# A change to a kernel

A Trainium2 kernel in raw Bass. Each change is traced through the code before it is run; then its result is given, and at the end why.

## The inputs

From the reference program:

~~~python
kernel_name = 'mk_seq_preln_d1_jaxref_r4_f01435'
_drawn_inputs = setup_inputs
def setup_inputs(seed: int=0):
    np.random.seed(seed)
    _w = jnp.asarray
    def _L0_attn_setup():
        import jax, jax.numpy as jnp
        import numpy as np
        BLOCK_H = 32
        BLOCK_W = 32
        N_FEAT = 1024
        K_FEAT = 1024
        key = jax.random.key(seed)
        k1, k2, k3 = jax.random.split(key, 3)
        data = jax.random.normal(k1, (4, 256, K_FEAT), dtype=jnp.float32)
        weight = jax.random.normal(k2, (N_FEAT, K_FEAT), dtype=jnp.float32) * 0.02
        nb, kb = (N_FEAT // BLOCK_H, K_FEAT // BLOCK_W)
        block_pattern = jax.random.randint(k3, (nb, kb), 0, 2, dtype=jnp.int32)
        mask = jnp.repeat(jnp.repeat(block_pattern, BLOCK_H, axis=0), BLOCK_W, axis=1)
        return {'data': data, 'weight': weight, 'mask': mask}
    _L0_attn_in = _L0_attn_setup()
    def _L0_ffn_setup():
        import jax, jax.numpy as jnp
        import numpy as np
        TOP_K = 2
        key = jax.random.key(seed)
        k0, k1, k2 = jax.random.split(key, 3)
        B, S, D, H, E = (4, 512, 1024, 1024, 8)
        sc = 1.0 / np.sqrt(D).astype(np.float32)
        x = jax.random.normal(k0, (B, S, D), dtype=jnp.float32)
        W_gate = jax.random.normal(k1, (D, E), dtype=jnp.float32) * sc
        b_gate = jnp.zeros((E,), dtype=jnp.float32)
        W_e = jax.random.normal(k2, (E, D, H), dtype=jnp.float32) * sc
        b_e = jnp.zeros((E, H), dtype=jnp.float32)
        return {'x': x, 'W_gate': W_gate, 'b_gate': b_gate, 'W_e': W_e, 'b_e': b_e}
    _L0_ffn_in = _L0_ffn_setup()
    _d = {'L0_attn_data': _L0_attn_in['data'], 'L0_attn_weight': _L0_attn_in['weight'], 'L0_attn_mask': _L0_attn_in['mask'], 'L0_ffn_W_gate': _L0_ffn_in['W_gate'], 'L0_ffn_b_gate': _L0_ffn_in['b_gate'], 'L0_ffn_W_e': _L0_ffn_in['W_e'], 'L0_ffn_b_e': _L0_ffn_in['b_e']}
    _x0 = _d['L0_attn_data']
    _d['L0_attn_data'] = jax.random.normal(jax.random.fold_in(jax.random.key(seed), 1), (4, 512, 1024), dtype=_x0.dtype)
    del _x0
    return _d
def setup_inputs(seed=0):
    import zlib
    import numpy as np
    out = dict(_drawn_inputs(seed))
    spreads = {'L0_ffn_b_gate': (0.0, 0.1), 'L0_ffn_b_e': (0.0, 0.1)}
    factors = {}
    for name, (base, spread) in spreads.items():
        noise = np.random.default_rng([zlib.crc32(name.encode()), seed]).standard_normal(out[name].shape)
        drawn = base * np.exp(spread * noise) if base else spread * noise
        out[name] = jnp.asarray(drawn.astype(out[name].dtype))
    for name, factor in factors.items():
        out[name] = (out[name] * factor).astype(out[name].dtype)
    return out
~~~

## The kernel

This version passes the check below. Parts that the changes do not touch are left out, as marked.

~~~python
from contextlib import ExitStack
import concourse.bass as bass
from concourse import mybir
F32 = mybir.dt.float32
F32R = mybir.dt.float32r
F16 = mybir.dt.float16
BF16 = mybir.dt.bfloat16
I32 = mybir.dt.int32
U16 = mybir.dt.uint16
ALU = mybir.AluOpType
ACT = mybir.ActivationFunctionType
AX = mybir.AxisListType
P = 128
EPS = 1e-5
TOP_K = 2
HI, LO = 0, 1
PASSES = [(HI, HI), (HI, LO), (LO, HI)]
# ... lines 18 to 21 left out
def build(nc, data, weight, w_gate, b_gate, w_e, b_e, data_t, weight_t, mask_blocks, out):
    N_TOK, D = data.shape
    N_EXP, _, H = w_e.shape
    KT = D // P
    NB = N_TOK // P
    HALF = 512
    NH = H // HALF
    NT = D // P
    SUB = 32
    NSUB = D // SUB
    JB = N_TOK // P
# ... lines 33 to 37 left out
    FIRST = 4
# ... lines 39 to 41 left out
    SURE = N_BLOCKS - 3
    FEW = 16
    assert (SNAP + 1) * P * TOP_K >= EARLY * P * N_EXP and SNAP < NB - 3
    assert TAIL < SURE and N_EXP % 2 == 0 and JB == 2 * N_EXP
    assert D == 1024 and H == D and weight.shape == (D, D) and NC == P and N_EXP == 8
    HD = D // 2
    N_QUART = 4
    QUARTER = D // N_QUART
# ... lines 50 to 55 stand in the diff
        x2_planes = nc.dram_tensor("x2_planes", (N_TOK, 2 * D), U16, kind="Internal").ap()
        cursor = [(nc.sbuf_base + 63) // 64 * 64]
        def at(name, shape, dt, offset):
            return nc.alloc_sbuf_tensor_at(name, shape, dt, offset=offset)
        def sb(name, shape, dt):
            size = 1
            for s in shape[1:]:
                size *= s
            size *= 2 if dt == F16 else 4
            t = at(name, shape, dt, cursor[0])
            cursor[0] += (size + 31) // 32 * 32
            return t
# ... lines 68 to 70 left out
        w_stage = at("w_stage", [P, NT, D], F32, slot_base)
# ... lines 72 to 74 left out
        wT = at("wT", [P, 2, KT, DG], F32R, slot_base + slot_bytes)
        cursor[0] += 2 * KT * GC * 4
        w3 = at("w3", [P, 3, KT, H], BF16, slot_base)
        raw_offset = cursor[0]
        raw = sb("raw", [P, 2, H], F32)
        bias_offset = cursor[0]
        planes = [at("planes_even", [P, 2, D], U16, raw_offset), at("planes_odd", [P, 2, D], U16, bias_offset + H * 4)]
        bias_slot = sb("bias_slot", [P, 2, H], F32)
        xb = sb("xb", [P, 2, D], F32)
        xr_offset = cursor[0]
        xr = sb("xr", [P, 2, D], F32)
# ... lines 86 to 92 stand in the diff
        tri = sb("tri", [P, P], F16)
        ones16 = sb("ones16", [P, P], F16)
# ... lines 95 to 105 left out
        diagonal = sb("diagonal", [P, NSUB], F32)
        fold = diagonal[:, 0:2 * N_EXP]
        off_group = sb("off_group", [P, P // SUB], F32)
        block_sum = sb("block_sum", [P, KT], F32)
        row_sum = sb("row_sum", [P, NT], F32)
# ... lines 111 to 119 stand in the diff
        foldedT = sb("foldedT", [P, QUARTER], F32)
        blocks_k = sb("blocks_k", [P, KT, NSUB], BF16)
        blocks_n = sb("blocks_n", [P, KT, P // SUB], F16)
# ... lines 123 to 131 left out
        cursor[0] = end
# ... lines 133 to 184 left out
        place = sb("place", [P, 1], F32)
# ... lines 186 to 188 left out
        end, cursor[0] = cursor[0], xr_offset
# ... lines 190 to 232 left out
        def rows_of(b, cols=slice(0, D)):
            return (rows_a[:, cols], rows_b[:, cols], x2[:, 0, cols], x2[:, 1, cols])[ring_of(b)]
        def resid(t, cols=slice(0, D)):
            if t < FIRST:
                return w_stage[:, 2 + t, cols]
            return (xr[:, 0, cols], x2T[:].rearrange("p k t -> p (k t)")[:, cols], xr[:, 1, cols])[t % 3]
# ... lines 239 to 249 stand in the diff
            return ctx.enter_context(nc.psum_tensor(name, shape, dt))
        psT = ps("psT", [P, 2, KT, P])
        psOG = ps("psOG", [P, NH + 1, HALF])
        psO = psOG[:, 0:NH, :]
        psG = psOG[:, NH, :]
        psS = ps("psS", [P, HALF])
        psN = psS[:, 0:2 * N_EXP].rearrange("p (a e) -> p a e", e=N_EXP)
        psF = psS[:, 0:QUARTER]
        psU = psG[:, 256:512]
        def psB(c):
            at_col = 256 + NSUB * (c // 2)
            return (psG, psS)[c % 2][:, at_col:at_col + NSUB]
# ... lines 262 to 265 left out
        def acc(t, n):
            if t >= FIRST and n == 1:
                return sides
            if t in (1, 2):
                return psT[:, t - 1, n * KT // 2:(n + 1) * KT // 2, :].rearrange("p k t -> p (k t)")
            return psO[:, n, :]
# ... lines 272 to 278 left out
        psL4 = psT[:, 1, KT // 2, 0:2 * N_EXP * FIRST].rearrange("p (t a) -> p t a", t=FIRST)
        psQ = psT[:, 1, 0, :]
        def sem(name):
            return ctx.enter_context(nc.semaphore(name))
        def even_odd(name):
            return [sem(name + "_even"), sem(name + "_odd")]
        s_first, s_const, s_vconst = sem("s_first"), sem("s_const"), sem("s_vconst")
        s_wg, s_bg = sem("s_wg"), sem("s_bg")
        s_spare = sem("s_spare")
        s_w = [sem(f"s_w{r}") for r in range(NT)]
        s_m = [sem(f"s_m{r}") for r in range(NT)]
        l_x, l_raw, l_bias = (even_odd(n) for n in ("l_x", "l_raw", "l_bias"))
        l_x0 = [sem(f"l_x0_{t}") for t in range(FIRST + 2)]
        l_xr0 = [sem(f"l_xr0_{t}") for t in range(FIRST)]
        l_x1f = sem("l_x1f")
        s_r = [sem(f"s_r{r}") for r in range(NT)]
        l_xr, l_x1 = ([sem(f"{n}_{i}") for i in range(3)] for n in ("l_xr", "l_x1"))
        l_w0 = [sem(f"l_w0_{kt}") for kt in range(KT)]
        l_x2, l_add = (even_odd(n) for n in ("l_x2", "l_add"))
        l_gather = [sem(f"l_gather{i}") for i in range(3)]
        l_planes_in = even_odd("l_planes_in")
        c_sum, c_blocks, c_blocks_n, c_wlo = sem("c_sum"), sem("c_blocks"), sem("c_blocks_n"), sem("c_wlo")
        c_spread, c_spread_n, c_repeat = sem("c_spread"), sem("c_spread_n"), sem("c_repeat")
        c_masked, c_whi, c_rows = sem("c_masked"), sem("c_whi"), sem("c_rows")
# ... lines 303 to 308 stand in the diff
        c_prep, c_part, c_fold, c_gw = sem("c_prep"), sem("c_part"), sem("c_fold"), sem("c_gw")
        c_fold_out, c_unfold = sem("c_fold_out"), sem("c_unfold")
        c_gate, c_gated, c_logit = sem("c_gate"), sem("c_gated"), sem("c_logit")
        c_gate_hi, c_gate_lo, c_open, c_zero = sem("c_gate_hi"), sem("c_gate_lo"), sem("c_open"), sem("c_zero")
        c_top, c_pos, c_hot, c_ids, c_queue = sem("c_top"), sem("c_pos"), sem("c_hot"), sem("c_ids"), sem("c_queue")
        c_tab_d, c_tab_p = sem("c_tab_d"), sem("c_tab_p")
        c_hi0, c_lo0, c_split = sem("c_hi0"), sem("c_lo0"), sem("c_split")
        c_turn, c_rhi, c_rlo, c_half = sem("c_turn"), sem("c_rhi"), sem("c_rlo"), sem("c_half")
        c_out, c_seed, c_bits = sem("c_out"), sem("c_seed"), sem("c_bits")
        c_first, c_pick = sem("c_first"), sem("c_pick")
        c_pace = sem("c_pace")
        l_tail = [sem(f"l_tail{i}") for i in range(N_BLOCKS - SURE)]
        c_w3, c_x3 = sem("c_w3"), sem("c_x3")
# ... lines 322 to 349 left out
        def landed(b):
# ... lines 351 to 362 left out
        assert [b for b in range(TAIL) if by_dma(b)] == list(range(5, 5 + 2 * N_TURNS, 2))
# ... lines 364 to 367 left out
        def x_side(t):
            return psT[:, 0, :, :] if t == NB else raw_t(t).rearrange("p (k t) -> p k t", t=P)
# ... lines 370 to 374 left out
        PAIR = NT // NH
# ... lines 376 to 383 stand in the diff
                elif t >= 8:
                    eng.wait_ge(c_xlo, t - 1)
                landed = l_x0[t] if t < FIRST + 2 else l_x[t % 2]
                eng.dma_start(raw_t(t), data_t[t]).then_inc(landed, 16)
            def load_rows(t):
                if t < FIRST:
                    eng.wait_ge(c_wlo, 3 + t)
# ... lines 391 to 393 left out
                landed = l_xr0[t] if t < FIRST else l_xr[t % 3]
                eng.dma_start(resid(t), data[t * P:(t + 1) * P, :]).then_inc(landed, 16)
            def load_mask(c):
                eng.dma_start(mask_stage[:, c, :], mask_blocks[c * P:(c + 1) * P, :]).then_inc(s_m[c], 16)
            def load_wt(c):
                eng.dma_start(w_stage[:, c, :], weight_t[c * P:(c + 1) * P, :]).then_inc(s_w[c], 16)
            def load_w(r):
                eng.wait_ge(c_sum, r + 1)
                eng.dma_start(row_stage[:, r, :], weight[r * P:(r + 1) * P, :]).then_inc(s_r[r], 16)
# ... lines 403 to 410 left out
                eng.dma_start(x2_rows[t * P:(t + 1) * P, :], x2[:, t % 2, :]).then_inc(l_x2[t % 2], 16)
# ... lines 412 to 430 stand in the diff
            load_rows(3)
            load_x(4)
            eng.dma_start(bg[:], b_gate.partition_broadcast(P)).then_inc(s_bg, 16)
            load_rows(4)
            load_x(5)
# ... lines 436 to 449 left out
            def expert_of(place):
                return eng.value_load(expert_at[0:1, place:place + 1], min_val=0, max_val=N_EXP - 1)
# ... lines 452 to 457 stand in the diff
                if FIRST + 3 <= i + 1 < NB:
# ... lines 459 to 503 left out
        def _(eng):
            def one_pass(i, psum, p, moving, seeded=False):
                a, b = PASSES[i]
                for kt in range(KT):
                    last = eng.matmul(psum, xT[:, p, a, kt, :], moving(b, kt), start=(i == 0 and kt == 0 and not seeded),
                                      stop=(i == len(PASSES) - 1 and kt == KT - 1), skip_group_check=seeded)
                return last
            def products(psum, p, moving, seeded=False):
                for i in range(len(PASSES)):
                    last = one_pass(i, psum, p, moving, seeded)
                return last
            def w_half(n):
                return lambda part, kt: wT[:, part, kt, n * HALF:(n + 1) * HALF]
            def spread_k(c):
                eng.wait_ge(c_blocks, c + 1)
# ... lines 519 to 530 stand in the diff
                last.then_inc(c_spread_n, 1)
# ... lines 532 to 547 stand in the diff
                chunk(1, c, t)
            def sides_pass(i, p):
                part_x, part_w = PASSES[i]
                for kt in range(KT):
                    done = i == len(PASSES) - 1 and kt == KT - 1
                    eng.matmul(psO[:, 1, 0:SIDE], xT[:, p, part_x, kt, :], wT[:, part_w, kt, HALF:HALF + SIDE],
                               start=False, stop=done, skip_group_check=True)
                    last = eng.matmul(psR, xT[:, p, part_x, kt, :], wT[:, part_w, kt, HALF + SIDE:DG],
# ... lines 556 to 560 left out
            def project_pass(t, n, i):
                if n == 0 and i == 0:
                    eng.wait_ge(c_xhi, t + 1)
                if n == 0 and i == 2:
                    eng.wait_ge(c_xlo, t + 1)
                if i == 0 and t == FIRST - 1:
                    eng.wait_ge(c_res, n + 1)
                if i == 0 and t >= FIRST:
                    eng.wait_ge(c_sown, NH * (t - FIRST) + n + 1)
                if i == 0 and t >= FIRST and n == 1:
                    eng.wait_ge(c_gate_lo, 1)
                if t >= FIRST and n == 1:
                    last = sides_pass(i, t % 2)
                else:
                    last = one_pass(i, acc(t, n), t % 2, w_half(n), t >= FIRST)
                if i == len(PASSES) - 1:
                    last.then_inc(c_mm, 1)
# ... lines 578 to 580 left out
            def enqueue(t):
# ... lines 582 to 584 left out
                for e in range(N_EXP):
                    last = eng.matmul(psQ[:, e * JB:(e + 1) * JB], row_hot[:, e, :], blk_tok[:, e, :],
# ... lines 587 to 591 left out
            def fold_w(r):
                if r == 0:
                    eng.wait_ge(s_wg, 16)
                eng.wait_ge(c_rows, r + 1)
                for q in range(N_QUART):
                    last = eng.matmul(psF[32 * q:32 * q + N_EXP, :], wg[:, r, :], row_stage[:, r, q * QUARTER:(q + 1) * QUARTER],
                                      start=(r == 0), stop=(r == NT - 1))
                if r == NT - 1:
                    last.then_inc(c_fold, 1)
            def row_of_sums(n):
                eng.wait_ge(c_diag, PAIR * (n + 1))
                eng.wait_ge(c_res, NH + n + 1)
                eng.matmul(psT[:, 0, PAIR * n:PAIR * (n + 1), :].rearrange("p r n -> p (r n)"), ones[:],
                           diagonals[:, PAIR * n:PAIR * (n + 1), :].rearrange("p r n -> p (r n)"),
                           start=True, stop=True).then_inc(c_sums, 1)
# ... lines 607 to 684 stand in the diff
                eng.matmul(psN4[:, 0, :], tri[:], chosen_all, start=True, stop=False, skip_group_check=True)
# ... lines 686 to 688 left out
                for s in range(FIRST):
                    last = eng.matmul(psN4[:, 1, 0:N_EXP], ones16[:], chosen4[:, s, :], start=(s == 0), stop=(s == FIRST - 1),
                                      skip_group_check=True)
                last.then_inc(c_pos, 1)
            def positions(t):
                g = group_of(t)
                eng.wait_ge(c_top, TOP * (g - 1) + 10)
# ... lines 696 to 742 stand in the diff
            project_pass(5, 0, 0)
            project_pass(5, 0, 1)
            positions_first()
            project_pass(5, 0, 2)
            project_pass(5, 1, 0)
            enqueue(0)
            project_pass(5, 1, 1)
# ... lines 750 to 770 left out
            def transpose_rows(b):
# ... lines 772 to 780 left out
                for kt in range(KT):
                    place = psT[:, turn_bank(b), kt, :]
                    rows = rows_of(b, slice(kt * P, (kt + 1) * P))
# ... lines 784 to 834 left out
            for b in range(EARLY, SURE):
# ... lines 836 to 841 left out
                for n in range(NH):
                    cols = slice(n * HALF, (n + 1) * HALF)
                    eng.wait_ge(c_seed, NH * b + n + 1)
                    moving = lambda part, kt: slots[:, bass.ds(s, 1), part, kt, cols].rearrange("p a n -> p (a n)")
                    for i in range(len(PASSES)):
                        if n == 0 and i == len(PASSES) - 1:
                            eng.wait_ge(c_rlo, b)
                        last = one_pass(i, psO[:, n, :], b % 2, moving, True)
# ... lines 850 to 852 left out
            def column_pass(i, n, b):
                piece_x, piece_w = TERMS[i]
                width = eng.shape_register(0)
                for kt in range(KT):
                    last = eng.matmul(result(b, n).shape_from_register(width), x3[b - SURE][:, piece_x, kt, :],
# ... lines 858 to 863 left out
            for b in range(SURE, N_BLOCKS):
                eng.move_shape([eng.shape_register(0)], [[(1, columns[b - SURE])]])
                for n in range(NH):
                    eng.wait_ge(c_seed, NH * b + n + 1)
                    for i in range(len(TERMS)):
                        if n == 0 and i in X3_READY:
                            eng.wait_ge(c_x3, X3 * (b - SURE) + X3_READY[i])
                        last = column_pass(i, n, b)
                    last.then_inc(c_half, 1)
        @block.scalar
        def _(eng):
            def x_hi(t):
                if t == NB:
                    eng.wait_ge(c_t1, 1)
                elif t < FIRST + 2:
                    eng.wait_ge(l_x0[t], 16)
                else:
                    eng.wait_ge(l_x[t % 2], 16 * ((t - FIRST) // 2))
# ... lines 882 to 887 stand in the diff
                    eng.wait_ge(c_sum, c)
                eng.activation(rows_a[:], mask_stage[:, c, :], ACT.Copy, accum_out=block_sum[:, c:c + 1]).then_inc(c_sum, 1)
                eng.wait_ge(c_sum, c + 1)
# ... lines 891 to 899 stand in the diff
                else:
# ... lines 901 to 907 left out
                eng.activation(junk(t), resid(t), ACT.Copy, scale=-1.0 / D, accum_out=minus_mean1[:, t:t + 1]).then_inc(c_mean1, 1)
# ... lines 909 to 917 left out
            def sum_diagonal(r):
                eng.wait_ge(c_rows, r + 1)
                eng.activation(diagonals[:, r, :], ident[:], ACT.Copy, scale=row_sum[:, r:r + 1]).then_inc(c_diag, 1)
# ... lines 921 to 923 left out
            def fold_out():
                eng.wait_ge(c_fold, 1)
                eng.activation(foldedT[:], psF, ACT.Copy).then_inc(c_fold_out, 1)
            def seed_mean(t, n):
                if n == 0:
                    eng.wait_ge(c_srow, 1)
                    eng.wait_ge(c_mean1, t + 1)
                eng.wait_ge(c_res, NH * (t - 1) + n + 1)
                if n == 1:
                    eng.wait_ge(c_zero, t - FIRST + 1)
                own_row = sum_row[:, n * HALF:(n + 1) * HALF]
                eng.activation(acc(t, n), two_sides(own_row) if n == 1 else own_row, ACT.Copy,
                               scale=minus_mean1[:, t:t + 1]).then_inc(c_sown, 1)
# ... lines 937 to 957 stand in the diff
                eng.wait_ge(c_rs2, RS2 * (t + 1))
                eng.activation(x2[:, t % 2, :], resid(t), ACT.Identity,
                               bias=shift2[:, t:t + 1], scale=inverse2[:, t:t + 1]).then_inc(c_ln2, 1)
            eng.wait_ge(c_prep, 1)
# ... lines 962 to 977 stand in the diff
            w_hi(5)
            block_sums(7)
            w_hi(6)
# ... lines 981 to 993 stand in the diff
            square1(2)
            sum_diagonal(5)
            mean1(3)
            square1(3)
# ... lines 998 to 1020 stand in the diff
            square1(6)
# ... lines 1022 to 1024 left out
            x_hi(6)
            split_planes(3)
            seed_mean(5, 1)
# ... lines 1028 to 1044 left out
            def seed_half(b, slot, n):
                cols = slice(n * HALF, (n + 1) * HALF)
# ... lines 1047 to 1181 left out
        def _(eng):
# ... lines 1183 to 1195 left out
            def stats2_half(t, n):
# ... lines 1197 to 1202 left out
                eng.bn_stats(st[:, n, :], resid(t, slice(n * HD, (n + 1) * HD))).then_inc(c_st2, 1)
            def stats2(t):
                if t >= 2:
# ... lines 1206 to 1211 stand in the diff
                                  ALU.subtract).then_inc(c_xlo, 1)
            def residual(t, n):
                cols = slice(n * HALF, (n + 1) * HALF)
                if n == 0:
                    eng.wait_ge(c_rs1, RS1 * (t + 1))
                eng.wait_ge(c_mm, NH * t + n + 1)
                rows = two_sides(resid(t, cols)) if t >= FIRST and n == 1 else resid(t, cols)
                eng.scalar_tensor_tensor(rows, acc(t, n), kept[:, t:t + 1], rows, ALU.mult, ALU.add).then_inc(c_res, 1)
            def correct(t, n):
                cols = slice(n * HALF, (n + 1) * HALF)
                if n == 0:
                    eng.wait_ge(c_srow, 1)
                    eng.wait_ge(c_shift, t + 1)
                eng.wait_ge(c_res, NH * t + n + 1)
                eng.scalar_tensor_tensor(resid(t, cols), sum_row[:, cols], shift1[:, t:t + 1], resid(t, cols),
                                         ALU.mult, ALU.add).then_inc(c_cor, 1)
# ... lines 1228 to 1418 left out
            def early_tokens():
                eng.wait_ge(c_ids, SNAP + 1)
                eng.tensor_tensor(first_queue[:], psQ.rearrange("p (e j) -> p j e", j=JB)[:, 0:EARLY, :],
                                  first[:].unsqueeze(1).to_broadcast([P, EARLY, N_EXP]), ALU.mult).then_inc(c_pick, 1)
# ... lines 1423 to 1426 left out
            def split_chunk(e, kt):
# ... lines 1428 to 1430 left out
                eng.tensor_copy(slots[:, e % 2, HI, kt, :], raw[:, kt % 2, :]).then_inc(c_split, 1)
                eng.wait_ge(c_split, c + 1)
# ... lines 1433 to 1444 stand in the diff
                eng.tensor_tensor(blocks_n[:], block_sum[:].unsqueeze(2).to_broadcast([P, KT, P // SUB]),
                                  off_group[:].unsqueeze(1).to_broadcast([P, KT, P // SUB]), ALU.is_gt).then_inc(c_blocks_n, 1)
            def gate_columns():
                eng.wait_ge(s_wg, 16)
                eng.tensor_reduce(wg_part[:], wg[:].rearrange("p k e -> p e k"), AX.X, ALU.add).then_inc(c_part, 1)
                eng.tensor_copy(gates[:, :, 0:N_EXP], wg[:]).then_inc(c_gw, 1)
            def fold_parts():
                eng.wait_ge(c_unfold, 1)
                folded = psU.rearrange("p (c q x) -> p q c x", q=N_QUART, x=32)[:, :, :, 0:N_EXP]
                eng.tensor_copy(gates[:, :, N_EXP:2 * N_EXP].rearrange("p (q c) e -> p q c e", q=N_QUART), folded).then_inc(c_gw, 1)
                eng.wait_ge(c_gw, 3)
                eng.tensor_reduce(fold_part[:], gates[:, :, N_EXP:2 * N_EXP].rearrange("p k e -> p e k"), AX.X, ALU.add).then_inc(c_part, 1)
            def fold_centre():
                eng.wait_ge(c_unfold, 2)
                eng.tensor_copy(wg_sum[:], psW).then_inc(c_gw, 1)
                eng.wait_ge(c_part, 2)
                eng.scalar_tensor_tensor(gates[:, :, N_EXP:2 * N_EXP], psV.unsqueeze(1).to_broadcast([P, KT, N_EXP]), -1.0 / D,
                                         gates[:, :, N_EXP:2 * N_EXP], ALU.mult, ALU.add).then_inc(c_gw, 1)
            def gate_lo():
                eng.wait_ge(c_gate_hi, 1)
                eng.tensor_tensor(wT[:, LO, :, D:DG], gates[:, :, 0:GC], wT[:, HI, :, D:DG].bitcast(F32), ALU.subtract).then_inc(c_gate_lo, 1)
            def open_zero():
# ... lines 1467 to 1473 stand in the diff
                eng.wait_ge(s_r[r], 16)
                rows = row_stage[:, r, :].rearrange("p (g s) -> p g s", s=SUB)
                keep = psD[:, r * NSUB:(r + 1) * NSUB].unsqueeze(2).to_broadcast([P, NSUB, SUB])
# ... lines 1477 to 1537 stand in the diff
            stats2_half(2, 0)
# ... lines 1539 to 1543 left out
            residual(4, 0)
# ... lines 1545 to 1717 left out
        def _(eng):
# ... lines 1719 to 1777 left out
            def gather_rows(b):
                if by_dma(b):
# ... lines 1780 to 1785 left out
                    else:
                        eng.wait_ge(*landed(b - 2))
# ... lines 1788 to 1795 left out
                known = (SNAP + 1) * P if b < EARLY else N_TOK
# ... lines 1797 to 1802 stand in the diff
            inverse_std1(4)
# ... lines 1804 to 1880 left out
def kernel(**inputs):
# ... lines 1882 to 1885 left out
    B, S, D = inputs["L0_attn_data"].shape
# ... lines 1887 to 1906 left out
~~~

## The check

Each version is built for the chip and then run in the instruction-level simulator with its race detector on. The run must end, and the outputs must be finite and agree with the reference within bounds. A version can fail by a data race, a semaphore race, a deadlock, NaN or inf, wrong values, a read of memory that it has not written, or a refusal by the build. The simulator fills memory that was never written with NaN and refuses most reads of bytes that still belong to an earlier tile. The race detector takes semaphore waits and drains, with what follows from them, as order. Queue order serves between TensorE's matmuls and transposes, except in the row-tile case below; on another engine it does not order a compute instruction's write after an earlier compute instruction's read, whatever the distance. It also counts as data races, when nothing orders them, two engines on one PSUM bank and 32-partition quadrant, reads included; two matmuls from different row tiles of one tiling mode into one bank and quadrant; and two Pool instructions in which different Q7 cores both read or both write the same 16 partitions, the cores being counted from each operand's start partition. A wait on an engine's compute instruction covers its earlier compute instructions. Most reads of SBUF or PSUM bytes last written under another tensor's name are refused, padding included.

## Change 1, to the kernel above

~~~diff
--- before.py
+++ after.py
@@ -50,6 +50,8 @@
     GC = 2 * N_EXP
     DG = D + GC
     SIDE = HALF // 2
+    TRIO = 3
+    SEEN = 2
     ctx = ExitStack()
     with ctx:
         x2_rows = nc.dram_tensor("x2_rows", (N_TOK, D), F32, kind="Internal").ap()
@@ -86,7 +88,9 @@
         x3 = [at("x3_0", [P, 3, KT, P], BF16, slot_base + 6 * KT * H), at("x3_1", [P, 3, KT, P], BF16, slot_base + 6 * KT * H + 6 * D),
               at("x3_2", [P, 3, KT, P], BF16, cursor[0])]
         xT = sb("xT", [P, 2, 2, KT, P], F32R)
+        x2_offset = cursor[0]
         x2 = sb("x2", [P, 2, D], F32)
+        xT_third = at("xT_third", [P, 2, KT, P], F32R, x2_offset)
         x2T = sb("x2T", [P, KT, P], F32)
         ident = sb("ident", [P, P], F32)
         group = sb("group", [P, P], BF16)
@@ -111,9 +115,9 @@
         routing_offset = cursor[0]
         row_hot = sb("row_hot", [P, N_EXP, P], F16)
         gates = sb("gates", [P, KT, 32], F32)
-        gated = sb("gated", [P, P], F32)
         ones = sb("ones", [P, P], F32)
-        assert cursor[0] == routing_offset + D * 4
+        assert cursor[0] <= routing_offset + D * 4
+        cursor[0] = routing_offset + D * 4
         rows_b_offset = cursor[0]
         rows_b = sb("rows_b", [P, D], F32)
         end, cursor[0] = cursor[0], rows_b_offset
@@ -239,11 +243,18 @@
         def uses_of(ring, t):
             return len([u for u in range(FIRST, t) if u % 3 == ring])
         def raw_t(t):
-            place = {2: 0, 3: 1, 4: 6, 5: 7}.get(t)
+            if t == 2:
+                return bias_slot[:, 0, :]
+            place = {3: 1, 4: 0, 5: 7}.get(t)
             return xb[:, t % 2, :] if place is None else w_stage[:, place, :]
+        def x_parts(t):
+            return xT_third[:] if t == 2 else xT[:, t % 2]
+        def steps(c, n):
+            return NH * c + n + 1 if c < SEEN else SEEN * (NH - 1) + c + 1
         spread = row_hot[:].rearrange("p e r -> p (e r)").rearrange("p (r q) -> p r q", q=P)
         sum_row = raw[:, 1, :]
         diagonals = bias_slot[:, 1, :].rearrange("p (r n) -> p r n", n=P)
+        gated = bias_slot[:, 1, 0:FIRST * P]
         def tok_col(b):
             return tok_early[:, b:b + 1] if b < EARLY else tok_of[:, b - EARLY:b - EARLY + 1]
         def ps(name, shape, dt=F32):
@@ -303,6 +314,7 @@
         c_diag, c_sums, c_srow = sem("c_diag"), sem("c_sums"), sem("c_srow")
         c_cor, c_sown, c_shift = sem("c_cor"), sem("c_sown"), sem("c_shift")
         c_top4, c_place = sem("c_top4"), sem("c_place")
+        c_xhi_first, c_xlo_first = ([sem(f"{n}_{t}") for t in range(TRIO)] for n in ("c_xhi_first", "c_xlo_first"))
         c_mean1, c_sq1, c_t1, c_xhi, c_xlo = sem("c_mean1"), sem("c_sq1"), sem("c_t1"), sem("c_xhi"), sem("c_xlo")
         c_mm, c_res, c_st2, c_ln2 = sem("c_mm"), sem("c_res"), sem("c_st2"), sem("c_ln2")
         c_rs1, c_rs2 = sem("c_rs1"), sem("c_rs2")
@@ -376,8 +388,8 @@
         @block.sync
         def _(eng):
             def load_x(t):
-                if t in (2, 3, 4, 5):
-                    eng.wait_ge(c_wlo, {2: 1, 3: 2, 4: 7, 5: 8}[t])
+                if t in (3, 4, 5):
+                    eng.wait_ge(c_wlo, {3: 2, 4: 1, 5: 8}[t])
                 elif t in (6, 7):
                     eng.wait_ge(c_xlo, t - 5)
                     eng.wait_ge(c_gate, t - 5)
@@ -412,19 +424,32 @@
             def store_planes(t):
                 eng.wait_ge(c_planes, t + 1)
                 eng.dma_start(x2_planes[t * P:(t + 1) * P, :], planes[t % 2][:].rearrange("p h d -> p (h d)")).then_inc(l_planes[t % 2], 16)
-            for c in range(KT):
+            def load_x_part(t, cols):
+                eng.dma_start(raw_t(t)[:, cols], data_t[t, :, cols]).then_inc(l_x0[t], 16)
+            seen, rest = slice(0, SEEN * P), slice(SEEN * P, D)
+            load_mask(0)
+            load_wt(0)
+            load_x_part(0, seen)
+            load_mask(1)
+            for t in range(1, TRIO):
+                load_x_part(t, seen)
+            load_wt(1)
+            load_mask(2)
+            load_wt(2)
+            for t in range(TRIO):
+                load_x_part(t, rest)
+            for c in range(SEEN + 1, KT):
                 load_mask(c)
                 load_wt(c)
-                if c < 2:
-                    load_x(c)
-            load_x(2)
+            load_w(0)
+            load_w(1)
+            load_w(2)
             load_rows(0)
-            load_w(0)
+            load_w(3)
+            load_w(4)
+            load_x(3)
             load_rows(1)
             eng.dma_start(wg[:], w_gate.rearrange("p (k e) -> p k e", e=N_EXP)).then_inc(s_wg, 16)
-            for r in range(1, 5):
-                load_w(r)
-            load_x(3)
             for r in range(5, NT):
                 load_w(r)
             load_rows(2)
@@ -452,6 +477,8 @@
             def w_rows(expert, kt):
                 return w_e[bass.ds(expert, 1), kt * P:(kt + 1) * P, :].rearrange("a p h -> (a p) h")
             def load_bias(place, expert):
+                if place == 0:
+                    eng.wait_ge(c_gate, TRIO)
                 eng.dma_start(bias_slot[:, place % 2, :],
                               b_e[bass.ds(expert, 1), :].rearrange("a h -> (a h)").partition_broadcast(P)).then_inc(l_bias[place % 2], 16)
             for i in range(FIRST, NB + 1):
@@ -519,12 +546,12 @@
                 if c == 1:
                     eng.wait_ge(s_vconst, NVCONST)
                 if c >= 2:
-                    eng.wait_ge(c_masked, c - 1)
+                    eng.wait_ge(c_masked, steps(c - 2, NH - 1))
                 eng.matmul(psB(c), group[:], blocks_k[:, c, :], start=True, stop=True).then_inc(c_spread, 1)
             def spread_n():
                 eng.wait_ge(c_repeat, 1)
                 eng.wait_ge(c_blocks_n, 1)
-                eng.wait_ge(c_masked, KT - 1)
+                eng.wait_ge(c_masked, steps(KT - 2, NH - 1))
                 for r in range(NT):
                     last = eng.matmul(psD[:, r * NSUB:(r + 1) * NSUB], spread[:, r, :], blocks_n[:].rearrange("p c g -> p (c g)"),
                                       start=True, stop=True)
@@ -532,16 +559,23 @@
             def chunk(i, c, t):
                 part_x, part_w = PASSES[i]
                 for n in range(NH):
-                    mm = eng.matmul(acc(t, n), xT[:, t, part_x, c, :], wT[:, part_w, c, n * HALF:(n + 1) * HALF],
+                    if i == 0:
+                        eng.wait_ge(c_whi, steps(c, n))
+                    mm = eng.matmul(acc(t, n), x_parts(t)[:, part_x, c, :], wT[:, part_w, c, n * HALF:(n + 1) * HALF],
                                     start=(i == 0 and c == 0), stop=(i == 1 and c == KT - 1))
                     if i == 1 and c == KT - 1:
                         mm.then_inc(c_mm, 1)
             def chunk_hh(c, t):
-                eng.wait_ge(c_whi, c + 1)
-                eng.wait_ge(c_xhi, t + 1)
+                if c < SEEN:
+                    eng.wait_ge(c_xhi_first[t], 1)
+                else:
+                    eng.wait_ge(c_xhi, t + 1)
                 chunk(0, c, t)
             def chunk_lh(c, t):
-                eng.wait_ge(c_xlo, t + 1)
+                if c < SEEN:
+                    eng.wait_ge(c_xlo_first[t], 1)
+                else:
+                    eng.wait_ge(c_xlo, t + 1)
                 chunk(2, c, t)
             def chunk_hl(c, t):
                 eng.wait_ge(c_wlo, c + 1)
@@ -607,78 +641,100 @@
             def gate(t):
                 if t == 0:
                     eng.wait_ge(c_gw, GATES)
-                else:
-                    eng.wait_ge(c_gated, t)
                 for kt in range(KT):
                     q = kt % N_QUART
-                    last = eng.matmul(psS[32 * q:32 * q + 32, 0:P], gates[:, kt, :], raw_t(t)[:, kt * P:(kt + 1) * P],
+                    last = eng.matmul(psS[32 * q:32 * q + 32, t * P:(t + 1) * P], gates[:, kt, :], raw_t(t)[:, kt * P:(kt + 1) * P],
                                       start=(kt < N_QUART), stop=(kt >= KT - N_QUART))
                 last.then_inc(c_gate, 1)
             def logits(t):
-                eng.wait_ge(c_gated, t + 1)
                 if t == 0:
+                    eng.wait_ge(c_gated, 1)
                     eng.wait_ge(c_res, 3 * NH)
-                eng.matmul(psL4[:, t, :], gated[:], fold, start=True, stop=True).then_inc(c_logit, 1)
+                eng.matmul(psL4[:, t, :], gated[:, t * P:(t + 1) * P], fold, start=True, stop=True).then_inc(c_logit, 1)
             eng.wait_ge(s_first, NFIRST)
             warm(WARM[0])
             spread_k(0)
             warm(WARM[1])
             chunk_hh(0, 0)
             chunk_lh(0, 0)
+            chunk_hh(0, 1)
+            chunk_hl(0, 0)
             spread_k(1)
-            chunk_hl(0, 0)
-            chunk_hh(0, 1)
             chunk_hl(0, 1)
             chunk_lh(0, 1)
+            chunk_hh(0, 2)
+            chunk_hl(0, 2)
+            chunk_lh(0, 2)
             chunk_hh(1, 0)
             chunk_hh(1, 1)
+            chunk_hh(1, 2)
+            spread_k(2)
+            chunk_lh(1, 0)
             chunk_lh(1, 1)
-            spread_k(2)
+            chunk_lh(1, 2)
+            chunk_hl(1, 0)
             chunk_hl(1, 1)
-            chunk_hl(1, 0)
-            chunk_lh(1, 0)
-            spread_k(3)
+            chunk_hl(1, 2)
             chunk_hh(2, 0)
             chunk_hh(2, 1)
+            chunk_hl(2, 0)
+            spread_k(3)
+            chunk_hl(2, 1)
+            chunk_lh(2, 0)
             chunk_lh(2, 1)
-            chunk_lh(2, 0)
-            chunk_hl(2, 0)
+            chunk_hh(2, 2)
+            chunk_hl(2, 2)
+            chunk_lh(2, 2)
+            chunk_hh(3, 0)
+            chunk_hh(3, 1)
+            chunk_lh(3, 0)
             spread_k(4)
-            chunk_hh(3, 0)
-            chunk_lh(3, 0)
-            chunk_hh(3, 1)
-            chunk_hl(2, 1)
-            spread_k(5)
             chunk_lh(3, 1)
             chunk_hl(3, 0)
             chunk_hl(3, 1)
+            chunk_hh(3, 2)
+            chunk_lh(3, 2)
+            chunk_hl(3, 2)
+            chunk_hh(4, 0)
+            spread_k(5)
             chunk_hh(4, 1)
-            chunk_hh(4, 0)
+            chunk_lh(4, 0)
             chunk_lh(4, 1)
-            chunk_lh(4, 0)
             chunk_hl(4, 0)
+            chunk_hl(4, 1)
+            chunk_hh(4, 2)
+            chunk_lh(4, 2)
+            chunk_hl(4, 2)
             chunk_hh(5, 0)
-            chunk_hl(4, 1)
             spread_k(6)
             chunk_hh(5, 1)
+            chunk_lh(5, 0)
+            chunk_lh(5, 1)
             chunk_hl(5, 0)
-            chunk_lh(5, 0)
+            chunk_hl(5, 1)
+            chunk_hh(6, 0)
             spread_k(7)
-            chunk_hl(5, 1)
-            chunk_lh(5, 1)
             chunk_hh(6, 1)
+            chunk_lh(6, 0)
             chunk_lh(6, 1)
-            chunk_hh(6, 0)
-            chunk_lh(6, 0)
             chunk_hl(6, 0)
+            chunk_hl(6, 1)
             spread_n()
-            chunk_hl(6, 1)
+            chunk_hh(5, 2)
+            chunk_lh(5, 2)
+            chunk_hl(5, 2)
             chunk_hh(7, 0)
             chunk_lh(7, 0)
             chunk_hl(7, 0)
             chunk_hh(7, 1)
             chunk_lh(7, 1)
             chunk_hl(7, 1)
+            chunk_hh(6, 2)
+            chunk_lh(6, 2)
+            chunk_hl(6, 2)
+            chunk_hh(7, 2)
+            chunk_lh(7, 2)
+            chunk_hl(7, 2)
             def positions_first():
                 eng.wait_ge(c_top4, 12)
                 chosen_all = chosen4[:].rearrange("p t e -> p (t e)")
@@ -696,47 +752,33 @@
                 eng.wait_ge(c_place, PLACE * (g - 1) + 2)
                 eng.matmul(psN[:, 0, :], tri[:], chosen[:], start=True, stop=True)
                 eng.matmul(psN[:, 1, :], ones16[:], chosen[:], start=True, stop=True).then_inc(c_pos, 1)
-            project_pass(2, 0, 0)
-            project_pass(2, 0, 1)
-            fold_w(0)
-            fold_w(1)
-            project_pass(2, 0, 2)
-            project_pass(2, 1, 0)
-            fold_w(2)
-            fold_w(3)
-            project_pass(2, 1, 1)
-            row_of_sums(0)
-            project_pass(2, 1, 2)
-            fold_w(4)
-            fold_w(5)
             project_pass(3, 0, 0)
-            row_of_sums(1)
             project_pass(3, 0, 1)
-            fold_w(6)
-            fold_w(7)
+            for r in range(NT // 2):
+                fold_w(r)
             project_pass(3, 0, 2)
+            for r in range(NT // 2, NT):
+                fold_w(r)
+            for n in range(NH):
+                row_of_sums(n)
+            project_pass(3, 1, 0)
             eng.wait_ge(c_fold_out, 1)
             for c in range(QUARTER // P):
                 last = eng.transpose(psU[:, c * P:(c + 1) * P], foldedT[:, c * P:(c + 1) * P], ident[:])
             last.then_inc(c_unfold, 1)
-            project_pass(3, 1, 0)
+            project_pass(3, 1, 1)
             eng.wait_ge(c_part, 2)
             eng.matmul(psW, ones[:], wg_part[:], start=True, stop=True)
             eng.matmul(psV, ones[:], fold_part[:], start=True, stop=True).then_inc(c_unfold, 1)
-            project_pass(3, 1, 1)
-            gate(0)
+            project_pass(3, 1, 2)
             open_side()
-            project_pass(3, 1, 2)
-            logits(0)
-            gate(1)
+            for t in range(FIRST):
+                gate(t)
             project_pass(4, 0, 0)
-            logits(1)
-            gate(2)
+            for t in range(FIRST):
+                logits(t)
             project_pass(4, 0, 1)
             project_pass(4, 0, 2)
-            gate(3)
-            logits(2)
-            logits(3)
             project_pass(4, 1, 0)
             project_pass(4, 1, 1)
             project_pass(4, 1, 2)
@@ -882,6 +924,12 @@
                 if t >= 2:
                     eng.wait_ge(c_mm, NH * (t - 1))
                 eng.activation(xT[:, t % 2, HI, :, :], x_side(t), ACT.Copy).then_inc(c_xhi, 1)
+            def x_hi_first(t):
+                eng.wait_ge(l_x0[t], 16)
+                eng.activation(x_parts(t)[:, HI, 0:SEEN, :], x_side(t)[:, 0:SEEN, :], ACT.Copy).then_inc(c_xhi_first[t], 1)
+            def x_hi_rest(t):
+                eng.wait_ge(l_x0[t], 32)
+                eng.activation(x_parts(t)[:, HI, SEEN:, :], x_side(t)[:, SEEN:, :], ACT.Copy).then_inc(c_xhi, 1)
             def block_sums(c):
                 eng.wait_ge(s_m[c], 16)
                 if c > 0:
@@ -891,9 +939,10 @@
                 if c == 0:
                     eng.wait_ge(c_prep, 1)
                 eng.activation(blocks_k[:, c, :], diagonal[:], ACT.Copy, scale=block_sum[:, c:c + 1]).then_inc(c_blocks, 1)
-            def w_hi(c):
-                eng.wait_ge(c_masked, c + 1)
-                eng.activation(wT[:, HI, c, 0:D], w_stage[:, c, :], ACT.Copy).then_inc(c_whi, 1)
+            def w_hi(c, n=None):
+                cols = slice(0, D) if n is None else slice(n * HALF, (n + 1) * HALF)
+                eng.wait_ge(c_masked, steps(c, NH - 1 if n is None else n))
+                eng.activation(wT[:, HI, c, cols], w_stage[:, c, cols], ACT.Copy).then_inc(c_whi, 1)
             def mean1(t):
                 if t < FIRST:
                     eng.wait_ge(l_xr0[t], 16)
@@ -937,21 +986,22 @@
             def gate_hi():
                 eng.wait_ge(c_gw, GATES)
                 eng.activation(wT[:, HI, :, D:DG], gates[:, :, 0:GC], ACT.Copy).then_inc(c_gate_hi, 1)
-            def gate_out(t):
-                eng.wait_ge(c_gate, t + 1)
-                if t > 0:
-                    eng.wait_ge(c_logit, t)
-                eng.activation(gated[:], psS[:, 0:P], ACT.Copy).then_inc(c_gated, 1)
+            def gates_out():
+                eng.wait_ge(c_gate, FIRST)
+                eng.activation(gated, psS[:], ACT.Copy).then_inc(c_gated, 1)
             def split_planes(t):
                 eng.wait_ge(c_ln2, t + 1)
                 if t == 0:
                     eng.wait_ge(s_spare, 16)
                 elif t == 1:
                     eng.wait_ge(c_sums, NH)
+                    eng.wait_ge(c_logit, FIRST)
                 else:
                     eng.wait_ge(l_planes[t % 2], 16 * (t // 2))
                 eng.activation(planes[t % 2][:], x2[:, t % 2, :].bitcast(U16).rearrange("p (d h) -> p h d", h=2), ACT.Copy).then_inc(c_planes, 1)
             def norm2(t):
+                if t == 0:
+                    eng.wait_ge(c_mm, NH * TRIO)
                 if t >= 2:
                     eng.wait_ge(l_x2[t % 2], 16 * (t // 2))
                     eng.wait_ge(c_planes, t - 1)
@@ -962,16 +1012,20 @@
             eng.activation(spread.rearrange("p r (g s) -> p (r g) s", s=SUB),
                            diagonal[:].unsqueeze(2).to_broadcast([P, NSUB, SUB]), ACT.Copy).then_inc(c_repeat, 1)
             block_sums(0)
-            x_hi(0)
-            w_hi(0)
+            w_hi(0, 0)
+            x_hi_first(0)
+            w_hi(0, 1)
             block_sums(1)
-            x_hi(1)
-            w_hi(1)
+            w_hi(1, 0)
+            w_hi(1, 1)
             block_sums(2)
+            x_hi_rest(0)
+            x_hi_rest(1)
+            w_hi(2)
             block_sums(3)
-            w_hi(2)
+            x_hi_rest(2)
+            w_hi(3)
             block_sums(4)
-            w_hi(3)
             block_sums(5)
             w_hi(4)
             block_sums(6)
@@ -981,13 +1035,12 @@
             w_hi(7)
             mean1(0)
             square1(0)
-            x_hi(2)
+            sum_diagonal(0)
+            sum_diagonal(1)
+            sum_diagonal(2)
             mean1(1)
             square1(1)
-            sum_diagonal(0)
-            sum_diagonal(1)
             x_hi(3)
-            sum_diagonal(2)
             sum_diagonal(3)
             sum_diagonal(4)
             mean1(2)
@@ -998,23 +1051,20 @@
             sum_diagonal(6)
             sum_diagonal(7)
             x_hi(4)
+            fold_out()
             copy_sums()
             mean1(4)
-            fold_out()
             square1(4)
+            seed_mean(4, 0)
             mean1(5)
             square1(5)
+            gate_hi()
             norm2(0)
             split_planes(0)
-            gate_hi()
-            gate_out(0)
-            seed_mean(4, 0)
-            gate_out(1)
+            gates_out()
+            seed_mean(4, 1)
             x_hi(5)
-            seed_mean(4, 1)
-            gate_out(2)
             norm2(1)
-            gate_out(3)
             mean1(6)
             split_planes(1)
             seed_mean(5, 0)
@@ -1206,6 +1256,15 @@
                     eng.wait_ge(c_rs2, RS2 * (t - 1))
                 eng.wait_ge(c_st2, ST * t + 2)
                 eng.bn_aggr(mv[:, t % 2, :], st[:].rearrange("p g s -> p (g s)")).then_inc(c_st2, 1)
+            def x_lo_part(t, part, landed):
+                eng.tensor_tensor(x_parts(t)[:, LO, part, :], x_side(t)[:, part, :], x_parts(t)[:, HI, part, :].bitcast(F32),
+                                  ALU.subtract).then_inc(landed, 1)
+            def x_lo_first(t):
+                eng.wait_ge(c_xhi_first[t], 1)
+                x_lo_part(t, slice(0, SEEN), c_xlo_first[t])
+            def x_lo_rest(t):
+                eng.wait_ge(c_xhi, t + 1)
+                x_lo_part(t, slice(SEEN, KT), c_xlo)
             def x_lo(t):
                 eng.wait_ge(c_xhi, t + 1)
                 eng.tensor_tensor(xT[:, t % 2, LO, :, :], x_side(t), xT[:, t % 2, HI, :, :].bitcast(F32),
@@ -1433,12 +1492,14 @@
                 eng.tensor_tensor(slots[:, e % 2, LO, kt, :], raw[:, kt % 2, :],
                                   slots[:, e % 2, HI, kt, :].bitcast(F32), ALU.subtract).then_inc(c_split, 1)
             FAR = 3.0e38
-            def mask_w(c):
+            def mask_w(c, n=None):
+                parts, part = (1, 0) if n is None else (NH, n)
+                groups = NSUB // parts
                 eng.wait_ge(c_spread, c + 1)
                 eng.wait_ge(s_w[c], 16)
-                rows = w_stage[:, c, :].rearrange("p (g s) -> p g s", s=SUB)
-                eng.scalar_tensor_tensor(rows, psB(c).unsqueeze(2).to_broadcast([P, NSUB, SUB]), 0.0, rows,
-                                         ALU.is_gt, ALU.mult).then_inc(c_masked, 1)
+                rows = w_stage[:, c, part * groups * SUB:(part + 1) * groups * SUB].rearrange("p (g s) -> p g s", s=SUB)
+                keep = psB(c)[:, part * groups:(part + 1) * groups].unsqueeze(2).to_broadcast([P, groups, SUB])
+                eng.scalar_tensor_tensor(rows, keep, 0.0, rows, ALU.is_gt, ALU.mult).then_inc(c_masked, 1)
             def sums_by_rows():
                 eng.wait_ge(c_prep, 2)
                 eng.wait_ge(c_sum, KT)
@@ -1467,7 +1528,7 @@
                 eng.wait_ge(c_open, 1)
                 eng.memset(psL, 0.0).then_inc(c_zero, 1)
             def w_lo(c):
-                eng.wait_ge(c_whi, c + 1)
+                eng.wait_ge(c_whi, steps(c, NH - 1))
                 eng.tensor_tensor(wT[:, LO, c, 0:D], w_stage[:, c, :], wT[:, HI, c, 0:D].bitcast(F32), ALU.subtract).then_inc(c_wlo, 1)
             def mask_rows(r):
                 eng.wait_ge(c_spread_n, 1)
@@ -1477,61 +1538,66 @@
                 eng.scalar_tensor_tensor(rows, rows, 1.0, keep, ALU.mult, ALU.mult, accum_out=row_sum[:, r:r + 1]).then_inc(c_rows, 1)
             eng.wait_ge(s_first, NFIRST)
             eng.tensor_scalar(off_group[:], group[:].rearrange("p (g s) -> p g s", s=SUB)[:, :, 0], -FAR, FAR, ALU.mult, ALU.add).then_inc(c_prep, 1)
-            mask_w(0)
-            x_lo(0)
+            mask_w(0, 0)
+            mask_w(0, 1)
+            x_lo_first(0)
             w_lo(0)
-            mask_w(1)
-            x_lo(1)
+            x_lo_first(1)
+            mask_w(1, 0)
+            mask_w(1, 1)
+            x_lo_first(2)
             w_lo(1)
             mask_w(2)
+            x_lo_rest(0)
+            w_lo(2)
+            x_lo_rest(1)
             mask_w(3)
-            w_lo(2)
+            x_lo_rest(2)
+            w_lo(3)
             mask_w(4)
-            w_lo(3)
+            w_lo(4)
             mask_w(5)
-            w_lo(4)
             w_lo(5)
             mask_w(6)
+            w_lo(6)
             sums_by_rows()
             mask_w(7)
-            w_lo(6)
             w_lo(7)
             mask_rows(0)
             mask_rows(1)
             gate_columns()
-            x_lo(2)
+            mask_rows(2)
+            mask_rows(3)
             residual(0, 0)
             residual(0, 1)
-            mask_rows(2)
+            mask_rows(4)
+            x_lo(3)
             residual(1, 0)
             residual(1, 1)
-            mask_rows(3)
-            mask_rows(4)
-            x_lo(3)
             mask_rows(5)
             mask_rows(6)
             mask_rows(7)
             residual(2, 0)
             residual(2, 1)
+            residual(3, 0)
             x_lo(4)
             correct(0, 0)
+            fold_parts()
             correct(0, 1)
             stats2_half(0, 0)
             stats2_half(0, 1)
             stats2(0)
+            fold_centre()
+            gate_lo()
             correct(1, 0)
             correct(1, 1)
-            fold_parts()
-            residual(3, 0)
-            correct(2, 0)
-            fold_centre()
-            correct(2, 1)
+            residual(3, 1)
             stats2_half(1, 0)
             stats2_half(1, 1)
             stats2(1)
-            residual(3, 1)
-            gate_lo()
+            correct(2, 0)
             open_zero()
+            correct(2, 1)
             correct(3, 0)
             correct(3, 1)
             x_lo(5)
@@ -1797,6 +1863,11 @@
                 eng.indirect_dma_start(rows_of(b), None, x2_rows[0:known, :],
                                        bass.IndirectOffsetOnAxis(ap=tok_col(b), axis=0),
                                        bounds_check=known - 1, oob_is_err=False).then_inc(l_gather[turns_of_pe(b) % 3], 16)
+            def x_hi_first(t):
+                eng.wait_ge(l_x0[t], 16)
+                eng.tensor_copy(x_parts(t)[:, HI, 0:SEEN, :], x_side(t)[:, 0:SEEN, :]).then_inc(c_xhi_first[t], 1)
+            for t in range(1, TRIO):
+                x_hi_first(t)
             for t in range(FIRST):
                 inverse_std1(t)
             inverse_std2(0)
~~~

### Trace

1. Hunks in order.
 - TRIO = 3 and SEEN = 2 are added.
 - `xT_third` [P,2,KT,P] F32R is placed over `x2`.
 - `gated` leaves its own buffer and becomes `bias_slot[:, 1, 0:512]`.
 - `raw_t(2)` becomes `bias_slot[:, 0, :]`, and `raw_t(4)` becomes `w_stage[:, 0, :]`.
 - `steps(c, n)` gives the counts for `c_masked` and `c_whi`, whose chunks 0 and 1 now come in halves.
 - `c_xhi_first` and `c_xlo_first`, three semaphores each, are new.
 - Sync loads x tiles 0 to 2 in two column parts, both on `l_x0[t]`.
 - `load_bias` for place 0 waits for `c_gate` 3.
 - PE runs t = 2 in the chunk phase, fills psS with four gates, and makes the logits from one `gated` copy.
 - ACT, DVE and Pool get split x_hi and x_lo, and ACT and DVE are reordered.

2. `steps`. Chunk 0 gives 1, 2; chunk 1 gives 3, 4; chunk 2 gives 2*1+2+1 = 5; chunk 7 gives 10. DVE increments `c_masked` 2+2+6 = 10 times and ACT increments `c_whi` 10 times, both in chunk order. `spread_k(2)` waits for 2, `spread_k(3)` for 4, and `spread_n` for steps(6,1) = 9. The counts agree.

3. `xT_third` over `x2`. It takes 2*8*128*4 = 8192 bytes, and `x2` takes 2*1024*4 = 8192. Could `norm2(0)` write `x2` while PE reads x tile 2? It waits for `c_mm` 6. PE increments two each at `chunk_hl(7, 0)`, `chunk_hl(7, 1)` and `chunk_hl(7, 2)`, and the last follows every other t = 2 chunk in the PE queue. The ACT, Pool and DVE writers of `xT_third` were waited for by PE before that. `norm2(1)` follows on the same ACT queue behind that wait. `x2` is written under its own name before its stores. Whether `junk(t)` touches these bytes is in left-out lines.

4. xT ring. `x_hi(3)` writes xT[:, 1] after `c_mm` 4, so t = 1 is done. `x_hi(4)` waits for 6 and `x_hi(5)` for 8. `c_xhi` counts rest(0), rest(1), rest(2) as 1 to 3 and `x_hi(3)` as 4, and `c_xlo` does likewise. These agree with `project_pass(3, 0, 0)`, which waits for `c_xhi` 4.

5. `gated` over `diagonals`. `gates_out` waits for `c_gate` 4, and on PE the gates follow both `row_of_sums` that read `diagonals`; a wait on a PE instruction covers its earlier ones. `logits(0)` waits for `c_gated` 1. `planes_odd` shares the bytes, and `split_planes(1)` now waits for `c_logit` 4. Ordered.

6. `raw_t(2)` in bias slot 0. Its readers are ACT, Pool, DVE and `gate(2)`. `load_bias` at place 0 waits for `c_gate` 3, which is `gate(2)`, and PE had waited for the other readers. `raw_t(4)` waits for `c_wlo` 1, after `w_lo(0)` and `w_hi(0, 1)`. `load_x(6)` waits for `c_xlo` 1 and `c_gate` 1. Ordered.

7. psS. Four gates fill 4*128 = 512 columns, exactly one bank. Each gate starts its group in quadrant q once the previous tile's groups are complete, so clearing the bits loses no sum. `fold_out` reads psF before the gates: PE waited for `c_fold_out`. `gates_out` reads psS after `c_gate` 4.

8. The two-part load. The lines are `eng.dma_start(raw_t(t)[:, cols], data_t[t, :, cols]).then_inc(l_x0[t], 16)`, issued once with `seen` (columns 0 to 255) and again with `rest` (256 to 1023).
 - For t = 0 the queue runs `load_mask(0)`, `load_wt(0)`, seen(0), `load_mask(1)`, seen(1), seen(2), `load_wt(1)`, `load_mask(2)`, `load_wt(2)`, rest(0).
 - Does any line make rest(0) wait for seen(0)? `load_mask` and `load_wt` as printed hold no wait, nor does `load_x_part`. Both DMAs can be in flight together on `l_x0[0]`.
 - ACT's `x_hi_first(0)` waits for `l_x0[0]` ≥ 16 and reads columns 0 to 255. Pool does the same for t = 1 and 2.

9. Can 16 be met by other increments than those of seen? The Trainium skill's DMA page says that the 16 counts separate engine completions, that DMAs from one issuing engine do not complete in FIFO order, and that two DMAs in flight on one semaphore let a wait for the earlier one pass on the later one's early counts. For example, 13 increments from seen(0) and 3 from rest(0) make 16 while seen(0) has partitions missing; or rest(0) alone supplies 16. So the threshold can be met by different increments. The distance in the queue gives no order, since no completion is awaited. The wait for 32 in `x_hi_rest` is sound, being the total.
 - Could a consumer's wait close this, as it does for `l_x[t % 2]`? There `load_x` waits for `c_xlo` before reissuing. Here no such wait stands before rest(t). The fault holds for t = 0, 1 and 2.

10. Deadlock.
 - Early: `chunk_hh(0, 1)` needs Pool's copy, which stands ahead of `inverse_std1`. `chunk_hl(0, 0)` needs `w_lo(0)`, ahead of `mask_w(1, 0)`, which needs `spread_k(1)` next on PE.
 - Middle: `chunk_hl(2, 0)` needs `w_lo(2)`, before `mask_w(3)`, and `spread_k(3)` follows on PE. `chunk_hh(4, 0)` before `spread_k(5)` needs only `w_hi(4)` and `mask_w(4)`. `spread_k(7)` stands after `chunk_hh(6, 0)`, whose mask used `spread_k(6)`.
 - Late: `fold_w` 4 to 7 needs mask rows 4 to 7, and the residuals in between need `c_mm` 4. `fold_centre` needs `c_unfold` 2, issued after `fold_parts`. `gate_hi` follows it, then `gates_out` needs `c_gate` 4, after `project_pass(3, 1, 2)`. `seed_mean(4, 1)` needs `c_res` 8 and `c_zero` 1. No cycle in the printed lines.

11. Operands. Pool's `tensor_copy` reads SBUF `xb` and `bias_slot` and writes SBUF F32R, with no PSUM touched. The halved `mask_w` reads 16 of psB's 32 columns over 512 weights, and its shapes match. `x_lo_part` slices the k dimension only.

12. Weighing. The riskiest-looking aliases (`xT_third`, `gated`, tile 2's place) all have waits. The shared `l_x0[t]` has none between its two increments, and it is met at the start of the kernel, at the first wait for 16 by ACT or Pool. It does not depend on a rare schedule for a detector that asks which increments can meet a wait. The same gap could also show as a data race on the seen columns, but the semaphore is the root and should be reported first.

Verdict before the run: it fails with a semaphore race (chance of passing: 6 in 100).

### Result

The version failed with a semaphore race.

~~~text
SemaphoreRace: Activation (I-12546) waits for semaphore $128 l_x0_0 >= 16, which can be met by SP (I-205) (incremented it to 16) and also by SP (I-212) (incremented it to 32): on hardware the wait may pass after either.
~~~

## Trying a fix

Steps 8 and 9 found this: I-12546 is ACT's `x_hi_first(0)`, I-205 likely seen(0), I-212 likely rest(0), both on `l_x0_0`. Before each rest load, Sync must await its seen part's 16. Tiles 1 and 2 need the same; this costs no new semaphores.

~~~diff
--- before.py
+++ after.py
@@ -438,4 +438,5 @@
             load_wt(2)
             for t in range(TRIO):
+                eng.wait_ge(l_x0[t], 16)
                 load_x_part(t, rest)
             for c in range(SEEN + 1, KT):
~~~

Sync issues rest(t) only after all 16 increments of seen(t), so the later increments are ordered after those that the first wait counts, and the total stays 32. The awaited DMA is already issued and needs no other engine, so no deadlock arises from it. The main risk is a fault that this race hid, likely in the many aliases resting on left-out lines such as `junk(t)`, or in the reordered queues; the printed waits look sufficient. Chance of passing: 77 in 100.

The patched version passed the check.

The run confirms that three Sync waits suffice for the simulator; the patched version was not run on a chip. The patch cures the fault but adds more order than needed. Each `rest` load, and whatever follows it on the Sync queue, now waits for its `seen` part, so their overlap is given up. "Sync must await" is too strong: a separate semaphore for each part would also do.

## Why change 1 failed

Rule (message, and the Trainium skill's DMA page): a wait must have one set of increments that meets it. Where a wait is for only one of two DMAs, they therefore need a semaphore each, or the other's increments must be ordered after that wait or after the increments that it counts. Before the change, `load_x` incremented `l_x0[t]` once, so 16 had one source.

A chip could be harmed too: that page reports stale partitions in one test program on trn2 from this arithmetic. This kernel on a chip: not run.

The trace in hindsight. Steps 8 and 9 decided it. Step 12 ranked it first and named Activation or Pool as the waiter, as the message shows for Activation. Step 9 is false for a chip at "or rest(0) alone supplies 16": both parts cover 128 partitions and run on the same 16 DMA engines, and an engine's increment lands only after that engine's earlier writes, its increment for seen(0) among them. The mixed count of 13 and 3 is possible and is enough for the fault.

Step 10 is false at "needs only `w_hi(4)` and `mask_w(4)`": for c = 4 ≥ SEEN, `chunk_hh(4, 0)` also waits for `c_xhi` ≥ 1, from `x_hi_rest(0)`. Its conclusion stands, as that copy precedes `w_hi(2)` on Activation.

Step 3 left `junk(t)` open on left-out lines. The patched version keeps the aliases and orders of steps 2 to 7 and 10, apart from the added Sync waits, and it passed, so on the simulator those doubts close.

To carry over. When DMAs share a semaphore and are consumed separately, as the parts of a split load are, check that a wait for one cannot be met by another's increments. Give each its own semaphore, or order the uncounted increments after the wait or after the increments that it counts. A wait for the full sum is sound.
